# A change to a kernel

A Trainium2 kernel in raw Bass. Each change is traced through the code before it is run; then its result is given, and at the end why.

## The inputs

The reference program's inputs, by name, type and shape:

~~~text
x: float32 [4, 512, 256]
ctx_1024: float32 [4, 512, 256]
g_xattn: float32 [2]
g_ffn: float32 [2]
L0_ffn_gate_w: float32 [32, 256]
L0_ffn_expert_gate: float32 [32, 128, 256]
L0_ffn_expert_up: float32 [32, 128, 256]
L0_ffn_expert_down: float32 [32, 256, 128]
L0_ffn_shared_gate_w: float32 [128, 256]
L0_ffn_shared_up_w: float32 [128, 256]
L0_ffn_shared_down_w: float32 [256, 128]
L1_xattn_w_sim: float32 [768]
L1_xattn_b_sim: float32 [1]
L1_xattn_W_qv: float32 [1024, 256]
L1_xattn_b_qv: float32 [256]
L1_ffn_gate_w: float32 [8, 256]
L1_ffn_gate_bias: float32 [8]
L1_ffn_w1: float32 [8, 256, 256]
L1_ffn_w3: float32 [8, 256, 256]
L1_ffn_w2: float32 [8, 256, 256]
L1_ffn_sw1: float32 [512, 256]
L1_ffn_sw3: float32 [512, 256]
L1_ffn_sw2: float32 [256, 512]
~~~

## The kernel

This version passes the check below. Parts that the changes do not touch are left out, as marked.

~~~python
from contextlib import ExitStack
import concourse.bass as bass
from concourse import mybir
P = 128
BATCH, SEQ, DIM = 4, 512, 256
TOKENS = BATCH * SEQ
TILES = TOKENS // P
TPB = SEQ // P
CH = DIM // P
HEADS, HD = 16, 16
PAIRS = HEADS // 2
BAND = 64
WIN = P + 2 * BAND
KCOLS = TOKENS + 2 * BAND
KPIECES = ((0, P + WIN), (P + WIN, P + WIN + 896), (P + WIN + 896, KCOLS))
VGROUPS = ((0, 5), (5, 9), (9, 13), (13, 17))
VTILES = TILES + 1
VW = 3 * HD + 1
MASKED = -1e9
# ... lines 20 to 23 left out
E1, TOP1 = 8, 2
SH0, SH1 = 1, 4
NB0 = SH0 + E0
NB1 = SH1 + 2 * E1
# ... lines 28 to 36 left out
def f32(ap):
    return ap.bitcast(F32)
def late(t, n):
    return not isinstance(t, int) or t >= n
def gated_xattn_moe_kernel(nc, x_in, kt_in, v_in, ctx_in, ctxt_in, consts_in, gates_in, rw0_in, w0_in,
                           wsim_in, w1row_in, bsim_in, wqv_in, bqv_in, rw1_in, rbias1_in, w1_in, out):
    ctx = ExitStack()
    with ctx:
        def sb(name, shape, dt, scope=ctx):
            return scope.enter_context(nc.sbuf_tensor(name, shape, dt))
        def sem(name):
            return ctx.enter_context(nc.semaphore(name))
        bank = [ctx.enter_context(nc.psum_tensor(f"bank{i}", [P, 512], F32)) for i in range(8)]
        x = sb("x", [P, TILES, DIM], F32)
        consts = sb("consts", [P, P + 2 + TPB * WIN], F32)
        ident = consts[:, 0:P]
        head_mask = consts[:, P:P + 2]
        band_f32 = consts[:, P + 2:P + 2 + TPB * WIN]
        gates = sb("gates", [P, 4], F32)
# ... lines 56 to 62 left out
        kst = sb("kst", [P, PAIRS, KCOLS], F32R, a0)
        kraw = sb("kraw", [P, 2, 896], F32, a0)
        khl0 = sb("khl0", [P, 2, 2, P + WIN], F32R, a0)
        khl1 = sb("khl1", [P, 2, 2, 896], F32R, a0)
        v3 = sb("v3", [P, VTILES, HEADS, VW], BF16, a0)
        vraw = sb("vraw", [P, 2, 5, DIM], F32, a0)
# ... lines 69 to 82 left out
        xn = sb("xn", [P, TILES, DIM], F32)
# ... lines 84 to 93 left out
        cw = sb("cw", [P, TILES, NB0], F32, rt)
        rraw = sb("rraw", [P, CH, E0], F32, rt)
        rwhl = sb("rwhl", [P, CH, 2 * E0], F32R, rt)
        rbias = sb("rbias", [P, E1], F32, rt)
# ... lines 98 to 111 left out
        a1 = ExitStack()
        craw = sb("craw", [P, CH, SEQ], F32, a1)
        ctxh = sb("ctxh", [P, CH, SEQ], F32R, a1)
        ctxl = sb("ctxl", [P, CH, SEQ], F32R, a1)
# ... lines 116 to 124 stand in the diff
        prob1 = sb("prob1", [P, TPB, SEQ], F32, a1)
        p1th = sb("p1th", [P, TPB, SEQ], F32R, a1)
        p1tl = sb("p1tl", [P, TPB, SEQ], F32R, a1)
        hqh = sb("hqh", [P, CH, SEQ], F32R, a1)
        hql = sb("hql", [P, CH, SEQ], F32R, a1)
        prod = sb("prod", [P, CH, SEQ], F32, a1)
        prodh = sb("prodh", [P, CH, SEQ], F32R, a1)
        prodl = sb("prodl", [P, CH, SEQ], F32R, a1)
# ... lines 133 to 157 left out
        s_const = sem("const_loaded")
        s_bandf = sem("band_loaded")
        s_gates = sem("gates_loaded")
        s_x = [sem(f"x_loaded{b}") for b in range(BATCH)]
        s_kraw = sem("kraw_loaded")
        s_vraw = [sem(f"vraw_loaded{i}") for i in range(2)]
# ... lines 164 to 166 left out
        s_ln = [sem(f"ln_stats{i}") for i in range(4)]
        s_lnp = [sem(f"ln_rsqrt{i}") for i in range(4)]
        s_fill = sem("pool_filled")
        s_khi = sem("k_hi")
        s_klo = sem("k_lo")
        s_kst0 = [sem(f"k_stacked0_{g}_") for g in range(4)]
        s_kst = [None] + [sem(f"k_stacked{i}") for i in (1, 2)]
        s_va = sem("v_parts_act")
        s_vd = sem("v_parts_dve")
# ... lines 176 to 183 left out
        s_pt = sem("probs_transposed")
        s_pth = sem("pt_hi")
        s_ptl = sem("pt_lo")
        s_pv = sem("pv_done")
# ... lines 188 to 190 left out
        s_xa = sem("x_attended")
# ... lines 192 to 218 left out
        moe = [Moe(0), Moe(1)]
# ... lines 220 to 223 left out
        s_out = sem("out_stored")
        block = ctx.enter_context(nc.Block())
        UNITS = TILES * PAIRS
# ... lines 227 to 247 left out
        def attention_tensor(pe):
            pe.wait_ge(s_const, 16)
            for h in range(2):
                q_transpose(pe, 0, h, 0, bank[TURN_BANKS[2 + h]])
            def step(t, k, par, last):
                u = 8 * t + k
                if not last:
# ... lines 255 to 259 left out
                    if isinstance(t, int) and t == 0 and k % 2 == 0:
                        pe.wait_ge(s_kst0[k // 2], 64)
                    bank_free(pe, t, S_TURN[k])
                    sp = s_bank(k, par)
# ... lines 264 to 285 left out
                if late(u, 5):
# ... lines 287 to 289 left out
                    if kk == 0 or kk == 4:
                        if late(tt, 1):
                            pe.wait_ge(s_o, 2 * (2 * (tt - 1) + kk // 4 + 1))
                        if isinstance(t, int) and t == 0:
                            pe.wait_ge(s_fill, 2)
                            pe.wait_ge(s_vd, 2)
# ... lines 296 to 308 left out
                    mm.then_inc(s_pv, 1)
# ... lines 310 to 312 left out
            for piece in (1, 2):
                pe.wait_ge(s_kst[piece], 256)
            pe.wait_ge(s_vd, 2 * len(VGROUPS))
            pe.wait_ge(s_band, BATCH)
# ... lines 317 to 325 left out
        def q_stack(act, t, h, src):
# ... lines 327 to 329 left out
            nc.scalar.activation(qst[:, 4 * h:4 * h + 4, :], src[:, :].rearrange("p (a b) -> p a b", a=4),
                                 ACT.Copy).then_inc(s_qst, 1)
# ... lines 332 to 334 left out
        def k_hi(s):
            raw, parts = k_parts(s)
            nc.scalar.wait_ge(s_kraw, 16 * (s + 1))
            if s == 2:
                nc.scalar.wait_ge(s_kst[1], 256)
            nc.scalar.activation(parts[:, 0], raw, ACT.Copy).then_inc(s_khi, 1)
# ... lines 341 to 346 left out
        def v_act(g, j):
            if j == 0:
                nc.scalar.wait_ge(s_vraw[g % 2], 16 * (g // 2 + 1))
            else:
                nc.scalar.wait_ge(s_vd, 2 * g + 1)
            nc.scalar.activation(v_part(g, j), v_raw(g), ACT.Copy).then_inc(s_va, 1)
        def v_dve(g, j):
            nc.vector.wait_ge(s_va, 2 * g + j + 1)
            if j == 0:
                nc.vector.tensor_tensor(v_raw(g), v_raw(g), v_part(g, 0), ALU.subtract).then_inc(s_vd, 1)
            else:
                nc.vector.tensor_tensor(v_part(g, 2), v_raw(g), v_part(g, 1), ALU.subtract).then_inc(s_vd, 1)
        EARLY = {0: ("v", 0, 1), 2: ("v", 1, 0), 4: ("v", 1, 1), 5: ("v", 2, 0), 7: ("v", 2, 1), 8: ("k", 2, 0),
                 10: ("v", 3, 0), 12: ("v", 3, 1)}
        def attention_scalar(act):
            k_hi(0)
            act.wait_ge(s_gates, 16)
            nc.scalar.activation(tg[:, :], gates[:, :], ACT.Tanh).then_inc(s_tg, 1)
# ... lines 365 to 368 left out
            def step(t, k, par, last):
                u = 8 * t + k
                if late(u, 3) and not (isinstance(u, int) and u - 3 >= UNITS):
                    act.wait_ge(s_pt, u - 2)
                    if late(u, 7):
                        act.wait_ge(s_pv, u - 6)
                    nc.scalar.activation(pth[:, (k + 1) % 4], bank[2 + (k + 1) % 2][:, :].rearrange("p (a b) -> p a b", a=2),
                                         ACT.Copy).then_inc(s_pth, 1)
# ... lines 377 to 405 left out
        def attention_vector(dve):
# ... lines 407 to 416 left out
            def k_lo(s):
                raw, parts = k_parts(s)
                dve.wait_ge(s_khi, s + 1)
                nc.vector.tensor_tensor(parts[:, 1], raw, f32(parts[:, 0]), ALU.subtract).then_inc(s_klo, 1)
            def o_sum(t, h):
                n = 2 * t + h
                dve.wait_ge(s_pv, 8 * t + 4 * h + 4)
                if late(t, 1):
                    dve.wait_ge(s_xa, n - 1)
                ov = bank[6 + h][:, 0:8 * VW].rearrange("p (a b) -> p a b", a=8)
# ... lines 427 to 431 left out
            ln_stats(dve, 0, 0)
# ... lines 433 to 435 left out
            dve.wait_ge(s_bandf, 16)
            nc.vector.tensor_copy(band[:, 0:TPB, :], band_f32.rearrange("p (t w) -> p t w", t=TPB)).then_inc(s_band, 1)
# ... lines 438 to 441 left out
            def step(t, k, par, last):
                u = 8 * t + k
                if not last:
# ... lines 445 to 455 left out
                    if isinstance(t, int) and u in (7, 10, 12):
                        ln_stats(dve, 0, {7: 1, 10: 2, 12: 3}[u])
                if late(u, 4) and not (isinstance(u, int) and u - 4 >= UNITS):
                    dve.wait_ge(s_pth, u - 3)
                    nc.vector.tensor_tensor(ptl[:, k % 4], bank[2 + k % 2][:, :].rearrange("p (a b) -> p a b", a=2),
# ... lines 461 to 466 left out
            dve.wait_ge(s_lnp[0], 2 * BATCH)
            with dve.Fori(0, (TILES - 4) // 4) as i:
                for j in range(4):
                    for k in range(PAIRS):
                        step(4 * i + 2 + j, k, j % 2, False)
# ... lines 472 to 479 stand in the diff
            def q_lo(t, par):
                pool.wait_ge(s_qn, 2 * t + 2)
                full = qf[:, par].rearrange("p (a b) -> p a b", a=PAIRS).unsqueeze(2).broadcast_to([P, PAIRS, 2, 32])
                nc.gpsimd.tensor_tensor(qn[:, par, :, 2:4], full, f32(qn[:, par, :, 0:2]), ALU.subtract).then_inc(s_ql, 1)
            def q_mask(t, par, h):
# ... lines 485 to 488 left out
                for hh in range(2):
                    m = head_mask[:, hh:hh + 1].unsqueeze(2).broadcast_to([P, 4, P])
                    nc.gpsimd.tensor_tensor(qm[:, par, hh, pairs], f32(qst[:, pairs, :]), m, ALU.mult).then_inc(s_qm, 1)
            def x_update(t, h):
                n = 2 * t + h
                pool.wait_ge(s_o, 2 * n + 2)
                nc.gpsimd.tensor_tensor(osum[:, h], osum[:, h],
                                        rdeng[:, h, :].unsqueeze(2).broadcast_to([P, PAIRS, HD]),
# ... lines 497 to 502 left out
                nc.gpsimd.tensor_tensor(xt, xt, osum[:, h].rearrange("p a b -> p (a b)"), ALU.add).then_inc(s_xa, 1)
            def tile(t, par):
# ... lines 505 to 509 left out
                if isinstance(t, int) and t == 1:
                    ln_rsqrt(pool, 0, 1)
                    ln_rsqrt(pool, 0, 2)
                if late(t, 1):
                    x_update(t - 1, 1)
                if isinstance(t, int) and t == 1:
                    ln_rsqrt(pool, 0, 3)
# ... lines 517 to 519 left out
            ln_rsqrt(pool, 0, 0)
            pool.wait_ge(s_const, 16)
# ... lines 522 to 526 left out
            pool.wait_ge(s_bandf, 16)
            for b in range(1, BATCH):
                nc.gpsimd.tensor_copy(band[:, TPB * b:TPB * b + TPB, :],
                                      band_f32.rearrange("p (t w) -> p t w", t=TPB)).then_inc(s_band, 1)
# ... lines 531 to 539 left out
        def ln_stats(dve, n, b):
            if n == 0:
                dve.wait_ge(s_x[b], 16)
            for t in range(TPB * b, TPB * b + TPB):
                op = nc.vector.bn_stats(stats[:, t, :], x[:, t, :])
            op.then_inc(s_ln[n], 1)
            dve.wait_ge(s_ln[n], 2 * b + 1)
            for t in range(TPB * b, TPB * b + TPB):
                op = nc.vector.bn_aggr(meanvar[:, t, :], stats[:, t, :])
            op.then_inc(s_ln[n], 1)
        def ln_rsqrt(pool, n, b):
            ts = slice(TPB * b, TPB * b + TPB)
            pool.wait_ge(s_ln[n], 2 * b + 2)
            nc.gpsimd.tensor_scalar(varp[:, ts], meanvar[:, ts, 1], EPS, None, ALU.add).then_inc(s_lnp[n], 1)
            pool.wait_ge(s_lnp[n], 2 * b + 1)
            nc.gpsimd.tensor_tensor(rstd[:, ts], varp[:, ts], minus_half[:, :], ALU.pow).then_inc(s_lnp[n], 1)
        def ln_norm(dve, n, b, ready):
            dve.wait_ge(s_lnp[n], 2 * b + 2)
            for t in range(TPB * b, TPB * b + TPB):
                op = nc.vector.tensor_scalar(xn[:, t, :], x[:, t, :], meanvar[:, t, 0:1], rstd[:, t:t + 1],
                                             ALU.subtract, ALU.mult)
            op.then_inc(ready, 1)
        def moe_prep_tensor(pe, L, m):
            ne = (E0, E1)[L]
            def transposes(b):
                pe.wait_ge(m.xn, b + 1)
                if b >= 2:
                    pe.wait_ge(m.xl, 2 * (b - 1))
                for c in range(CH):
                    for j in range(TPB):
                        mm = pe.transpose(bank[2 * (b % 2) + c][:, j * P:(j + 1) * P],
                                          xn[:, TPB * b + j, c * P:(c + 1) * P], ident)
                    mm.then_inc(m.tr, 1)
# ... lines 573 to 589 left out
        def moe_tensor(pe, L, m, nb):
# ... lines 591 to 609 left out
            def down(v, b, par):
# ... lines 611 to 614 left out
                if late(v, 3):
                    pe.wait_ge(m.acc, v - 2)
# ... lines 617 to 639 left out
        def moe_scalar(act, L, m, nb):
            def weights_hi(e, par, loaded):
# ... lines 642 to 644 left out
                nc.scalar.activation(wh[:, par], wraw[:, par], ACT.Copy).then_inc(m.whi, 1)
            def step(v, b):
# ... lines 647 to 650 left out
                nc.scalar.activation(sil[:, vp], bank[vp][:, :], ACT.Silu).then_inc(m.sil, 1)
# ... lines 652 to 654 left out
                nc.scalar.activation(hidh[:, vp], hid[:, vp], ACT.Copy).then_inc(m.hh, 1)
# ... lines 656 to 669 left out
        def moe_vector(dve, L, m, nb, routing):
            def add(v, e, b):
                vp = b % 2
                dve.wait_ge(m.y, v + 1)
                if late(v, 4):
                    dve.wait_ge(m.acc, v - 3)
# ... lines 676 to 681 left out
                op.then_inc(m.acc, 1)
            def step(v, e, b):
# ... lines 684 to 688 left out
                nc.vector.tensor_tensor(hid[:, vp], sil[:, vp], bank[2 + vp][:, :], ALU.mult).then_inc(m.h, 1)
# ... lines 690 to 698 left out
            with dve.Fori(1, (nb - 1) // 2) as i:
# ... lines 700 to 702 left out
            for e in range(2 * ((nb - 1) // 2), nb):
                for b in range(4):
                    step(4 * e + b, e, b)
            add(4 * nb - 1, nb - 1, 3)
        def moe_pool(pool, L, m, nb):
# ... lines 708 to 710 left out
            with pool.Fori(0, nb // 2) as i:
                for par in range(2):
                    low(2 * i + par, par)
            if nb % 2:
                low(nb - 1, 0)
        def moe_sync(sp, L, m, nb, w_in):
            wv = w_in.rearrange("e p c -> p e c")
            def load(e, par):
                if late(e, 2):
                    sp.wait_ge(m.wlo, e - 1)
                src = wv[:, e, :] if isinstance(e, int) else wv[:, bass.ds(e, 1), :]
                sp.dma_start(wraw[:, par], src).then_inc(m.wload[par], 16)
            load(0, 0)
            load(1, 1)
            with sp.Fori(1, nb // 2) as i:
                load(2 * i, 0)
                load(2 * i + 1, 1)
            if nb % 2:
                load(nb - 1, 0)
# ... lines 730 to 745 stand in the diff
                    cols = slice(b * SEQ, (b + 1) * SEQ)
                    nc.vector.tensor_tensor(xl[:, c, cols], bank[2 * (b % 2) + c][:, :], f32(xh[:, c, cols]),
                                            ALU.subtract).then_inc(m.xl, 1)
        def moe_prep_scalar(act, L, m):
            ne = (E0, E1)[L]
            act.wait_ge(m.rload, 16 + 16 * L)
            nc.scalar.activation(rwhl[:, :, 0:ne], rraw[:, :, 0:ne], ACT.Copy).then_inc(m.rhi, 1)
            for b in range(BATCH):
                for c in range(CH):
                    act.wait_ge(m.tr, 2 * b + c + 1)
                    nc.scalar.activation(xh[:, c, b * SEQ:(b + 1) * SEQ], bank[2 * (b % 2) + c][:, :],
                                         ACT.Copy).then_inc(m.xh, 1)
            act.wait_ge(m.lg, BATCH)
            for h in range(2):
                lv = bank[4 + h][:, 0:8 * 2 * ne].rearrange("p (t e) -> p t e", t=8)
                op = nc.scalar.activation(lgl[:, 8 * h:8 * h + 8, 0:ne], lv[:, :, ne:2 * ne], ACT.Copy)
# ... lines 762 to 779 left out
        def logits_sum(dve, link, m, ne):
            dve.wait_ge(m.lgl, 1)
            for h in range(2):
                lv = bank[4 + h][:, 0:8 * 2 * ne].rearrange("p (t e) -> p t e", t=8)
# ... lines 784 to 787 left out
        def over_experts(v, n):
            return v.unsqueeze(2).broadcast_to([P, TILES, n])
# ... lines 790 to 824 left out
        def route1_vector(dve, m):
# ... lines 826 to 840 left out
            def weights():
                link(nc.vector.tensor_scalar(cmp[:, :, :], rank[:, :, :], float(TOP1) - 0.5, None, ALU.is_lt))
                link(nc.vector.tensor_tensor(selw[:, :, 0:E1], cmp[:, :, :], sc[:, :, 0:E1], ALU.mult))
                link(nc.vector.tensor_scalar(selw[:, :, 0:E1], selw[:, :, 0:E1], tg[:, 3:4], None, ALU.mult))
            def spread():
                link(nc.vector.tensor_copy(cw[:, :, SH1:NB1].rearrange("p t (e k) -> p t e k", k=2),
                                           selw[:, :, 0:E1].unsqueeze(3).broadcast_to([P, TILES, E1, 2])))
            return softmax, order, weights, spread
        def route1_scalar(act, m):
            act.wait_ge(m.rs, 2)
            nc.scalar.activation(rep[:, :, 0:E1], msc[:, :, 0:E1], ACT.Exp).then_inc(m.ra, 1)
        A = s_a1
        def sync_a1(sp):
            sp.wait_ge(moe[0].acc, 4 * NB0)
            for b in range(BATCH):
                if b:
                    sp.wait_ge(A["clo"], b)
                sp.dma_start(craw[:, :, :], ctxt_in[:, :, b * SEQ:(b + 1) * SEQ]).then_inc(A["ctx_t"], 16)
                if b:
                    sp.wait_ge(A["tlo"], b)
                sp.dma_start(traw[:, :, :], ctx_in[:, b * TPB:(b + 1) * TPB, :]).then_inc(A["ctx"], 16)
                if b == 0:
                    sp.dma_start(wsim[:, :, :], wsim_in).then_inc(A["par"], 16)
                    sp.dma_start(w1row[:, :], w1row_in.broadcast_to([P, DIM])).then_inc(A["par"], 16)
                    sp.dma_start(bsim[:, :], bsim_in.broadcast_to([P, 1])).then_inc(A["par"], 16)
                    sp.dma_start(bqv[:, :], bqv_in.broadcast_to([P, DIM])).then_inc(A["par"], 16)
                    sp.dma_start(wqv[:, :, :], wqv_in).then_inc(A["wq"], 16)
        def tensor_a1(pe):
            def transposes(b):
                pe.wait_ge(A["xn"], b + 1)
                if b >= 1:
                    pe.wait_ge(A["a"], 2 * b)
                if b >= 2:
                    pe.wait_ge(A["hbc"], b - 1)
                for c in range(CH):
                    for j in range(TPB):
                        mm = pe.transpose(bank[2 + c][:, j * P:(j + 1) * P], xn[:, TPB * b + j, c * P:(c + 1) * P],
                                          ident)
                    mm.then_inc(A["tr"], 1)
            def scores(b):
                pe.wait_ge(A["alo"], b + 1)
                pe.wait_ge(A["clo"], b + 1)
                for j in range(TPB):
                    if 4 * b + j >= 2:
                        pe.wait_ge(A["p"], 4 * b + j - 1)
                    k = 0
                    for c in range(CH):
                        for ap_, cp in ((aench, ctxh), (aench, ctxl), (aencl, ctxh)):
                            mm = pe.matmul(bank[j % 2][:, :], ap_[:, c, j * P:(j + 1) * P], cp[:, c, :],
# ... lines 890 to 898 stand in the diff
                        pe.wait_ge(A["x"], 4 * b)
                    for j in range(TPB):
                        mm = pe.transpose(bank[4 + jc % 2][:, j * P:(j + 1) * P], prob1[:, j, jc * P:(jc + 1) * P],
                                          ident)
                    mm.then_inc(A["pt"], 1)
            def context_bar(b):
                pe.wait_ge(A["batt"], b + 1)
                if b + 1 < BATCH:
                    pe.wait_ge(A["a"], 2 * b + 4)
                for c in range(CH):
                    for j in range(TPB):
                        mm = pe.matmul(bank[2][:, c:c + 1], xn[:, TPB * b + j, c * P:(c + 1) * P], batt[:, j:j + 1],
                                       start=(j == 0), stop=(j == TPB - 1))
                mm.then_inc(A["hb"], 1)
            def attended(b):
                pe.wait_ge(A["tlo"], b + 1)
                if b:
                    pe.wait_ge(A["prod"], 2 * b)
                for c in range(CH):
                    k = 0
                    for jc in range(TPB):
                        if c == 0:
                            pe.wait_ge(A["ptl"], 4 * b + jc + 1)
                        for tp, pp in ((tokh, p1th), (tokh, p1tl), (tokl, p1th)):
                            mm = pe.matmul(bank[6 + c][:, :], tp[:, jc, c * P:(c + 1) * P], pp[:, jc, :],
                                           start=(k == 0), stop=(k == 11))
                            k += 1
                    mm.then_inc(A["hq"], 1)
            def output(b):
# ... lines 928 to 934 stand in the diff
                            if g == 0 and j0:
                                pe.wait_ge(A["x"], 4 * b + j - 1)
                            k = 0
                            for c in range(CH):
                                for fp, wp in ((fh, wqh), (fh, wql), (fl, wqh)):
                                    mm = pe.matmul(bank[4 + j % 2][:, 0:DIM], fp[:, c, j * P:(j + 1) * P],
                                                   wp[:, CH * g + c, :], start=(g == 0 and k == 0),
                                                   stop=(g == 2 and k == 5))
                                    k += 1
                            if g == 2:
# ... lines 945 to 968 stand in the diff
                    act.wait_ge(A["a"], 2 * b + c + 1)
                    nc.scalar.activation(aench[:, c, :], aenc[:, c, :], ACT.Copy).then_inc(A["ahi"], 1)
            def context(b):
                act.wait_ge(A["ctx_t"], 16 * b + 16)
                if b:
                    act.wait_ge(A["sim"], 4 * b)
                nc.scalar.activation(ctxh[:, :, :], craw[:, :, :], ACT.Copy).then_inc(A["chi"], 1)
            def tokens(b):
# ... lines 977 to 979 left out
                nc.scalar.activation(tokh[:, :, :], traw[:, :, :], ACT.Copy).then_inc(A["thi"], 1)
            def softmax(b):
                if b:
                    act.wait_ge(A["pt"], 4 * b)
                for j in range(TPB):
# ... lines 985 to 1007 stand in the diff
            context(0)
            encoder(0)
            tokens(0)
# ... lines 1011 to 1026 stand in the diff
                    dve.wait_ge(A["msim"], b)
                for j in range(TPB):
                    if 4 * b + j:
                        dve.wait_ge(A["r"], 4 * b + j)
                    nc.vector.tensor_tensor_reduce(out=junk[:, :], in0=xn[:, TPB * b + j, :], in1=w1row[:, :], scale=1.0,
                                                   scalar=bsim[:, 0:1], op0=ALU.mult, op1=ALU.add,
                                                   accum_out=rterm[:, j:j + 1]).then_inc(A["r"], 1)
            def encoder(b):
                if b:
                    dve.wait_ge(A["alo"], b)
                for c in range(CH):
                    dve.wait_ge(A["enc"], 2 * b + c + 1)
                    nc.vector.tensor_scalar(aenc[:, c, :], bank[2 + c][:, :], wsim[:, 1, c:c + 1], wsim[:, 0, c:c + 1],
                                            ALU.mult, ALU.add).then_inc(A["a"], 1)
                dve.wait_ge(A["ahi"], 2 * b + 2)
                nc.vector.tensor_tensor(aencl[:, :, :], aenc[:, :, :], f32(aench[:, :, :]),
                                        ALU.subtract).then_inc(A["alo"], 1)
            def maxima(b):
                for j in range(TPB):
                    dve.wait_ge(A["sim"], 4 * b + j + 1)
                    nc.vector.tensor_reduce(nm1[:, j:j + 1], bank[j % 2][:, :], AX_X, ALU.max,
# ... lines 1048 to 1062 left out
                dve.wait_ge(A["gmx"], b + 1)
                nc.vector.tensor_scalar(ngmx1[:, :], gmx1[:, :], -1.0, None, ALU.mult).then_inc(A["ngmx"], 1)
            def row_softmax(b):
                dve.wait_ge(A["ebt"], b + 1)
# ... lines 1067 to 1078 stand in the diff
                for c in range(CH):
# ... lines 1080 to 1091 stand in the diff
                for c in range(CH):
                    dve.wait_ge(A["prh"], 2 * b + c + 1)
                    nc.vector.tensor_tensor(prodl[:, c, :], prod[:, c, :], f32(prodh[:, c, :]),
                                            ALU.subtract).then_inc(A["prl"], 1)
            def residual(b):
                dve.wait_ge(A["xb"], TPB * (b + 1))
                for j in range(TPB):
                    t = TPB * b + j
                    dve.wait_ge(A["o"], t + 1)
                    nc.vector.scalar_tensor_tensor(out=x[:, t, :], in0=bank[4 + j % 2][:, 0:DIM], scalar=tg[:, 1:2],
                                                   in1=x[:, t, :], op0=ALU.mult, op1=ALU.add).then_inc(A["x"], 1)
            ln_stats(dve, 2, 0)
            ln_stats(dve, 2, 1)
            ln_norm(dve, 2, 0, A["xn"])
            dve.wait_ge(A["par"], 64)
            nc.vector.tensor_scalar(bqvg[:, :], bqv[:, :], tg[:, 1:2], None, ALU.mult).then_inc(A["bq"], 1)
            encoder(0)
# ... lines 1109 to 1143 stand in the diff
                nc.gpsimd.tensor_tensor(tokl[:, :, :], traw[:, :, :], f32(tokh[:, :, :]), ALU.subtract).then_inc(A["tlo"], 1)
            def add_bias(b):
# ... lines 1146 to 1228 stand in the diff
            moe_prep_tensor(pe, 0, moe[0])
            moe_tensor(pe, 0, moe[0], NB0)
            tensor_a1(pe)
            moe_prep_tensor(pe, 1, moe[1])
            moe_tensor(pe, 1, moe[1], NB1)
        @block.scalar
        def _(act):
            attention_scalar(act)
            moe_prep_scalar(act, 0, moe[0])
            route0_scalar(act, moe[0])
            moe_scalar(act, 0, moe[0], NB0)
            scalar_a1(act)
            moe_prep_scalar(act, 1, moe[1])
            route1_scalar(act, moe[1])
            moe_scalar(act, 1, moe[1], NB1)
        @block.vector
        def _(dve):
            attention_vector(dve)
            dve.wait_ge(s_xa, 2 * TILES)
            moe_prep_vector(dve, 0, moe[0])
            moe_vector(dve, 0, moe[0], NB0, route0_vector(dve, moe[0]))
            dve.wait_ge(moe[0].acc, 4 * NB0)
            vector_a1(dve)
            dve.wait_ge(A["x"], TILES)
            moe_prep_vector(dve, 1, moe[1])
            moe_vector(dve, 1, moe[1], NB1, route1_vector(dve, moe[1]))
        @block.gpsimd
        def _(pool):
            attention_pool(pool)
            for L, m, nb in ((0, moe[0], NB0), (1, moe[1], NB1)):
                if L == 1:
                    pool_a1(pool)
                for b in range(BATCH):
                    ln_rsqrt(pool, 1 + 2 * L, b)
                moe_pool(pool, L, m, nb)
# ... lines 1264 to 1269 left out
def kernel(**inputs):
# ... lines 1271 to 1287 left out
    consts = np.concatenate([np.eye(P), head] + [np.where(m, 0.0, MASKED) for m in masks], 1).astype(f)
# ... lines 1289 to 1308 left out
~~~

## The check

Each version is built for the chip and then run in the instruction-level simulator with its race detector on. The run must end, and the outputs must be finite and agree with the reference within bounds. A version can fail by a data race, a semaphore race, a deadlock, NaN or inf, wrong values, a read of memory that it has not written, or a refusal by the build. The simulator fills memory that was never written with NaN and refuses most reads of bytes that still belong to an earlier tile.

## Change 1, to the kernel above

~~~diff
--- before.py
+++ after.py
@@ -116,9 +116,9 @@
         traw = sb("traw", [P, TPB, DIM], F32, a1)
         tokh = sb("tokh", [P, TPB, DIM], F32R, a1)
         tokl = sb("tokl", [P, TPB, DIM], F32R, a1)
-        enc = sb("enc", [P, 2, CH, SEQ], F32, a1)
-        ench = sb("ench", [P, 2, CH, SEQ], F32R, a1)
-        encl = sb("encl", [P, 2, CH, SEQ], F32R, a1)
+        enc = sb("enc", [P, 3, CH, SEQ], F32, a1)
+        ench = sb("ench", [P, 3, CH, SEQ], F32R, a1)
+        encl = sb("encl", [P, 3, CH, SEQ], F32R, a1)
         aenc = sb("aenc", [P, CH, SEQ], F32, a1)
         aench = sb("aench", [P, CH, SEQ], F32R, a1)
         aencl = sb("aencl", [P, CH, SEQ], F32R, a1)
@@ -472,8 +472,11 @@
             for t in (TILES - 2, TILES - 1):
                 for k in range(PAIRS):
                     step(t, k, t % 2, False)
+            dve.wait_ge(s_xa, 2 * (TILES - TPB))
             for k in range(6):
                 step(TILES, k, 0, True)
+                if 2 <= k <= 4:
+                    ln_stats(dve, 1, k - 2)
         def attention_pool(pool):
             nc.gpsimd.memset(minus_half[:, :], -0.5).then_inc(s_fill, 1)
             nc.gpsimd.memset(v3[:, :, :, 3 * HD:VW], 1.0).then_inc(s_fill, 1)
@@ -730,16 +733,14 @@
         def moe_prep_vector(dve, L, m):
             n = 1 + 2 * L
             ne = (E0, E1)[L]
-            ln_stats(dve, n, 0)
-            ln_stats(dve, n, 1)
-            ln_norm(dve, n, 0, m.xn)
+            if L == 0:
+                ln_norm(dve, n, 0, m.xn)
+            ln_stats(dve, n, BATCH - 1)
             dve.wait_ge(m.rhi, 1)
             nc.vector.tensor_tensor(rwhl[:, :, ne:2 * ne], rraw[:, :, 0:ne], f32(rwhl[:, :, 0:ne]),
                                     ALU.subtract).then_inc(m.rlo, 1)
             for b in range(BATCH):
-                if b + 2 < BATCH:
-                    ln_stats(dve, n, b + 2)
-                if b + 1 < BATCH:
+                if b + 1 < BATCH and (L == 0 or b + 1 == BATCH - 1):
                     ln_norm(dve, n, b + 1, m.xn)
                 for c in range(CH):
                     dve.wait_ge(m.xh, 2 * b + c + 1)
@@ -890,9 +891,9 @@
                                            start=(k == 0), stop=(k == 5))
                             k += 1
                     mm.then_inc(A["sim"], 1)
-            def probs_transposed(b):
+            def probs_transposed(b, chunks):
                 pe.wait_ge(A["pn"], 4 * b + 4)
-                for jc in range(TPB):
+                for jc in chunks:
                     if jc >= 2:
                         pe.wait_ge(A["ptl"], 4 * b + jc - 1)
                     elif b:
@@ -928,7 +929,7 @@
                 pe.wait_ge(A["elo"], b + 1)
                 pe.wait_ge(A["wlo"], b + 1)
                 for j0 in (0, 2):
-                    for g, (fh, fl) in enumerate(((ench[:, b % 2], encl[:, b % 2]), (hqh, hql), (prodh, prodl))):
+                    for g, (fh, fl) in enumerate(((ench[:, b % 3], encl[:, b % 3]), (hqh, hql), (prodh, prodl))):
                         if g and j0 == 0:
                             pe.wait_ge(A["hql" if g == 1 else "prl"], 2 * b + 2)
                         for j in (j0, j0 + 1):
@@ -945,24 +946,26 @@
                                 mm.then_inc(A["o"], 1)
             transposes(0)
             scores(0)
+            transposes(1)
             for b in range(BATCH):
-                if b + 1 < BATCH:
-                    transposes(b + 1)
-                probs_transposed(b)
+                probs_transposed(b, (0, 1))
+                context_bar(b)
+                probs_transposed(b, (2, 3))
                 if b + 1 < BATCH:
                     scores(b + 1)
-                context_bar(b)
+                if b + 2 < BATCH:
+                    transposes(b + 2)
                 attended(b)
                 output(b)
         def scalar_a1(act):
             def encoder(b):
-                if b >= 2:
-                    act.wait_ge(A["o"], 4 * (b - 1))
-                    act.wait_ge(A["prod"], 2 * (b - 1))
+                if b >= 3:
+                    act.wait_ge(A["o"], 4 * (b - 2))
+                    act.wait_ge(A["prod"], 2 * (b - 2))
                 for c in range(CH):
                     act.wait_ge(A["tr"], 2 * b + c + 1)
-                    nc.scalar.activation(ench[:, b % 2, c, :], bank[2 + c][:, :], ACT.Copy).then_inc(A["ehi"], 1)
-                    nc.scalar.activation(enc[:, b % 2, c, :], bank[2 + c][:, :], ACT.Copy).then_inc(A["enc"], 1)
+                    nc.scalar.activation(ench[:, b % 3, c, :], bank[2 + c][:, :], ACT.Copy).then_inc(A["ehi"], 1)
+                    nc.scalar.activation(enc[:, b % 3, c, :], bank[2 + c][:, :], ACT.Copy).then_inc(A["enc"], 1)
                 if b:
                     act.wait_ge(A["sim"], 4 * b)
                 for c in range(CH):
@@ -985,23 +988,26 @@
                     act.wait_ge(A["nm"], 4 * b + j + 1)
                     nc.scalar.activation(prob1[:, j, :], bank[j % 2][:, :], ACT.Exp, bias=nm1[:, j:j + 1],
                                          accum_out=den1[:, j:j + 1]).then_inc(A["p"], 1)
+            def row_exp(b):
                 act.wait_ge(A["ngmx"], b + 1)
                 nc.scalar.activation(eb[:, :], msim[:, :], ACT.Exp, bias=ngmx1[:, :],
                                      accum_out=ebs[:, :]).then_inc(A["eb"], 1)
-            def probs_high(b):
-                if b:
+            def probs_high(b, chunks):
+                if b and 0 in chunks:
                     act.wait_ge(A["hq"], 2 * b)
-                for jc in range(TPB):
+                for jc in chunks:
                     act.wait_ge(A["pt"], 4 * b + jc + 1)
                     nc.scalar.activation(p1th[:, jc, :], bank[4 + jc % 2][:, :], ACT.Copy).then_inc(A["pth"], 1)
-            def features(b):
+            def weights_high(b):
                 act.wait_ge(A["w14"], b + 1)
                 if b:
                     act.wait_ge(A["o"], 4 * b)
                 nc.scalar.activation(wqh[:, 0:CH, :], w14[:, :, :], ACT.Copy).then_inc(A["whi"], 1)
+            def attended_high(b):
                 for c in range(CH):
                     act.wait_ge(A["hq"], 2 * b + c + 1)
                     nc.scalar.activation(hqh[:, c, :], bank[6 + c][:, :], ACT.Copy).then_inc(A["hqh"], 1)
+            def product_high(b):
                 for c in range(CH):
                     act.wait_ge(A["prod"], 2 * b + c + 1)
                     nc.scalar.activation(prodh[:, c, :], prod[:, c, :], ACT.Copy).then_inc(A["prh"], 1)
@@ -1011,16 +1017,25 @@
             act.wait_ge(A["wq"], 16)
             nc.scalar.activation(wqh[:, CH:3 * CH, :], wqv[:, CH:3 * CH, :], ACT.Copy).then_inc(A["wqs"], 1)
             softmax(0)
+            context(1)
+            row_exp(0)
+            encoder(1)
             for b in range(BATCH):
-                if b + 1 < BATCH:
-                    encoder(b + 1)
-                    context(b + 1)
-                probs_high(b)
+                probs_high(b, (0, 1))
+                weights_high(b)
+                probs_high(b, (2, 3))
                 if b + 1 < BATCH:
                     softmax(b + 1)
-                features(b)
+                if b + 2 < BATCH:
+                    context(b + 2)
+                attended_high(b)
+                if b + 1 < BATCH:
+                    row_exp(b + 1)
+                product_high(b)
                 if b + 1 < BATCH:
                     tokens(b + 1)
+                if b + 2 < BATCH:
+                    encoder(b + 2)
         def vector_a1(dve):
             def row_terms(b):
                 if b:
@@ -1067,12 +1082,12 @@
                 nc.vector.reciprocal(ebr[:, :], ebt[:, :]).then_inc(A["ebr"], 1)
                 dve.wait_ge(A["ebr"], b + 1)
                 nc.vector.tensor_scalar(batt[:, :], eb[:, :], ebr[:, 0:1], None, ALU.mult).then_inc(A["batt"], 1)
-            def probs_low(b):
-                for jc in range(TPB):
+            def probs_low(b, chunks):
+                for jc in chunks:
                     dve.wait_ge(A["pth"], 4 * b + jc + 1)
                     nc.vector.tensor_tensor(p1tl[:, jc, :], bank[4 + jc % 2][:, :], f32(p1th[:, jc, :]),
                                             ALU.subtract).then_inc(A["ptl"], 1)
-            def features(b):
+            def weights_by_bar(b):
                 dve.wait_ge(A["hb"], b + 1)
                 nc.vector.tensor_copy(hbar[:, :], bank[2][:, 0:CH]).then_inc(A["hbc"], 1)
                 dve.wait_ge(A["hbc"], b + 1)
@@ -1080,12 +1095,14 @@
                     op = nc.vector.scalar_tensor_tensor(out=w14[:, c, :], in0=wqv[:, 3 * CH + c, :], scalar=hbar[:, c:c + 1],
                                                         in1=wqv[:, c, :], op0=ALU.mult, op1=ALU.add)
                 op.then_inc(A["w14"], 1)
+            def weights_low(b):
                 dve.wait_ge(A["whi"], b + 1)
                 nc.vector.tensor_tensor(wql[:, 0:CH, :], w14[:, :, :], f32(wqh[:, 0:CH, :]),
                                         ALU.subtract).then_inc(A["wlo"], 1)
+            def features(b):
                 for c in range(CH):
                     dve.wait_ge(A["hqh"], 2 * b + c + 1)
-                    nc.vector.tensor_tensor(prod[:, c, :], enc[:, b % 2, c, :], bank[6 + c][:, :],
+                    nc.vector.tensor_tensor(prod[:, c, :], enc[:, b % 3, c, :], bank[6 + c][:, :],
                                             ALU.mult).then_inc(A["prod"], 1)
                     nc.vector.tensor_tensor(hql[:, c, :], bank[6 + c][:, :], f32(hqh[:, c, :]),
                                             ALU.subtract).then_inc(A["hql"], 1)
@@ -1109,35 +1126,48 @@
             dve.wait_ge(A["xn"], 1)
             row_terms(0)
             ln_norm(dve, 2, 1, A["xn"])
+            ln_stats(dve, 2, 2)
             maxima(0)
             normalised(0)
+            encoder(1)
             dve.wait_ge(A["wqs"], 1)
             nc.vector.tensor_tensor(wql[:, CH:3 * CH, :], wqv[:, CH:3 * CH, :], f32(wqh[:, CH:3 * CH, :]),
                                     ALU.subtract).then_inc(A["wq2"], 1)
             row_softmax(0)
+            ln_norm(dve, 2, 2, A["xn"])
+            row_terms(1)
             for b in range(BATCH):
-                if b + 1 < BATCH:
-                    encoder(b + 1)
-                    dve.wait_ge(A["xn"], b + 2)
-                    row_terms(b + 1)
-                probs_low(b)
-                if b + 2 < BATCH:
-                    ln_stats(dve, 2, b + 2)
+                probs_low(b, (0, 1))
+                weights_by_bar(b)
+                probs_low(b, (2, 3))
+                weights_low(b)
                 if b + 1 < BATCH:
                     maxima(b + 1)
                     normalised(b + 1)
+                if b + 3 < BATCH:
+                    ln_stats(dve, 2, b + 3)
                 features(b)
                 if b + 1 < BATCH:
                     row_softmax(b + 1)
+                if b + 3 < BATCH:
+                    ln_norm(dve, 2, b + 3, A["xn"])
                 if b + 2 < BATCH:
-                    ln_norm(dve, 2, b + 2, A["xn"])
+                    encoder(b + 2)
+                    dve.wait_ge(A["xn"], b + 3)
+                    row_terms(b + 2)
+                if b == BATCH - 1:
+                    for other in range(b):
+                        ln_stats(dve, 3, other)
+                    for other in range(b):
+                        ln_norm(dve, 3, other, moe[1].xn)
                 residual(b)
         def pool_a1(pool):
-            def low_parts(b):
+            def context_low(b):
                 pool.wait_ge(A["chi"], b + 1)
                 nc.gpsimd.tensor_tensor(ctxl[:, :, :], craw[:, :, :], f32(ctxh[:, :, :]), ALU.subtract).then_inc(A["clo"], 1)
+            def encoder_low(b):
                 pool.wait_ge(A["enc"], 2 * b + 2)
-                nc.gpsimd.tensor_tensor(encl[:, b % 2], enc[:, b % 2], f32(ench[:, b % 2]),
+                nc.gpsimd.tensor_tensor(encl[:, b % 3], enc[:, b % 3], f32(ench[:, b % 3]),
                                         ALU.subtract).then_inc(A["elo"], 1)
             def token_low(b):
                 pool.wait_ge(A["thi"], b + 1)
@@ -1146,83 +1176,40 @@
                 pool.wait_ge(A["xn"], b + 1)
                 for t in range(TPB * b, TPB * b + TPB):
                     nc.gpsimd.tensor_tensor(x[:, t, :], x[:, t, :], bqvg[:, :], ALU.add).then_inc(A["xb"], 1)
-            def row_sums(b):
+            def row_max(b):
                 pool.wait_ge(A["mx"], b + 1)
                 nc.gpsimd.partition_all_reduce(gmx1[:, :], mx1[:, :], P, RMAX).then_inc(A["gmx"], 1)
+            def row_sum(b):
                 pool.wait_ge(A["eb"], b + 1)
                 nc.gpsimd.partition_all_reduce(ebt[:, :], ebs[:, :], P, RADD).then_inc(A["ebt"], 1)
             ln_rsqrt(pool, 2, 0)
             ln_rsqrt(pool, 2, 1)
-            low_parts(0)
+            context_low(0)
+            encoder_low(0)
             pool.wait_ge(A["bq"], 1)
             add_bias(0)
-            row_sums(0)
+            ln_rsqrt(pool, 2, 2)
+            row_max(0)
             token_low(0)
+            row_sum(0)
+            context_low(1)
+            encoder_low(1)
+            add_bias(1)
             for b in range(BATCH):
                 if b + 1 < BATCH:
-                    low_parts(b + 1)
-                    add_bias(b + 1)
+                    row_max(b + 1)
+                if b + 3 < BATCH:
+                    ln_rsqrt(pool, 2, b + 3)
                 if b + 2 < BATCH:
-                    ln_rsqrt(pool, 2, b + 2)
+                    context_low(b + 2)
                 if b + 1 < BATCH:
-                    row_sums(b + 1)
+                    row_sum(b + 1)
+                if b + 2 < BATCH:
+                    add_bias(b + 2)
+                if b + 1 < BATCH:
                     token_low(b + 1)
-        @block.sync
-        def _(sp):
-            def load_keys(s):
-                if s >= 1:
-                    sp.wait_ge(s_klo, s)
-                a, b = KPIECES[s]
-                sp.dma_start(kraw[:, :, 0:b - a], kt_in[:, :, a:b]).then_inc(s_kraw, 16)
-            def load_values(g):
-                if g >= 2:
-                    sp.wait_ge(s_vd, 2 * g - 2)
-                a, b = VGROUPS[g]
-                sp.dma_start(vraw[:, g % 2, 0:b - a, :], v_in[:, a:b, :]).then_inc(s_vraw[g % 2], 16)
-            def load_x(b):
-                sp.dma_start(x[:, b * TPB:(b + 1) * TPB, :], x_in[:, b * TPB:(b + 1) * TPB, :]).then_inc(s_x[b], 16)
-            def stack_keys(s):
-                sp.wait_ge(s_klo, s + 1)
-                a, b = KPIECES[s]
-                parts = khl1 if s else khl0
-                for g in range(4):
-                    for r, part in enumerate((0, 1, 1, 0)):
-                        sp.dma_start(kst[32 * r:32 * r + 32, 2 * g:2 * g + 2, a:b].bitcast(F32),
-                                     parts[32 * g:32 * g + 32, part].bitcast(F32)).then_inc(s_kst[s] or s_kst0[g], 16)
-            load_x(0)
-            load_keys(0)
-            sp.dma_start(consts[:, 0:P + 2], consts_in[:, 0:P + 2]).then_inc(s_const, 16)
-            sp.dma_start(band_f32, consts_in[:, P + 2:]).then_inc(s_bandf, 16)
-            load_values(0)
-            sp.dma_start(gates[:, :], gates_in.broadcast_to([P, 4])).then_inc(s_gates, 16)
-            load_keys(1)
-            stack_keys(0)
-            load_values(1)
-            load_x(1)
-            load_values(2)
-            load_keys(2)
-            stack_keys(1)
-            load_x(2)
-            load_x(3)
-            load_values(3)
-            stack_keys(2)
-            for L, (nb, w_in, rw_in) in enumerate(((NB0, w0_in, rw0_in), (NB1, w1_in, rw1_in))):
-                m = moe[L]
-                if L == 0:
-                    sp.wait_ge(s_xa, 2 * TILES)
-                    sp.wait_ge(s_pv, UNITS)
-                    sp.dma_start(rraw[:, :, :], rw_in).then_inc(m.rload, 16)
-                else:
-                    sp.wait_ge(A["x"], TILES)
-                    sp.dma_start(rraw[:, :, 0:E1], rw_in).then_inc(m.rload, 16)
-                    sp.dma_start(rbias[:, :], rbias1_in.broadcast_to([P, E1])).then_inc(m.rload, 16)
-                moe_sync(sp, L, m, nb, w_in)
-                if L == 0:
-                    sync_a1(sp)
-            for b in range(BATCH):
-                sp.wait_ge(moe[1].acc, 4 * (NB1 - 1) + b + 1)
-                sp.dma_start(out[:, b * TPB:(b + 1) * TPB, :], x[:, b * TPB:(b + 1) * TPB, :]).then_inc(s_out, 16)
-            sp.wait_ge(s_out, 16 * BATCH)
+                if b + 2 < BATCH:
+                    encoder_low(b + 2)
         @block.tensor
         def _(pe):
             attention_tensor(pe)
~~~

### Trace

1. Hunks in order.
 - 116: `enc`, `ench`, `encl` grow from 2 to 3 slots.
 - 472: the attention tail of the vector engine gains `dve.wait_ge(s_xa, 2 * (TILES - TPB))` and `ln_stats(dve, 1, 0..2)`, which touch `stats`, `meanvar` and `s_ln[1]`.
 - 730: `moe_prep_vector` keeps only the stats of batch 3; for L=1 it keeps only the norm of batch 3.
 - 890 and 928: `probs_transposed` takes chunks; `output` indexes `b % 3`.
 - 945: tensor order changes, with `transposes` two ahead (banks 2, 3) and `context_bar` (bank 2) between the halves.
 - 945 to 1011, scalar: `encoder` is guarded from b >= 3, `softmax` and `features` are split, and the order is new.
 - 1067 to 1109, vector: `probs_low` and `features` are split, the order is new, and `ln_stats`/`ln_norm` of n=3 move into the last trip.
 - 1109 and 1146, pool: `low_parts` and `row_sums` are split, with a new order.
 - 1146 also deletes everything from `@block.sync` to `sp.wait_ge(s_out, 16 * BATCH)`; the next retained line is `@block.tensor`.

2. Slots. Each `enc`-type slot is CH*SEQ*4 = 2*512*4 = 4096 bytes per partition, so three tensors add 12288 bytes. The allocations around them are partly left out, so no total can be formed. Reuse: `encoder(3)` writes slot 0 and waits `A["o"] >= 4` and `A["prod"] >= 2`, which are the ends of `output(0)` and of the products of batch 0. The pool's `encl` read and write of batch 0 precede `elo`, which `output(0)` waited on. The slot reuse is ordered.

3. Attention tail. Does the 24 on `s_xa` get met? `x_update(t, h)` increments once per half tile, so 24 is tiles 0 to 11, which are exactly batches 0 to 2. At step (16, 2) the pool needs `s_o` values only up to tile 11, produced trips earlier. The new stats read updated `x`. For n=1, `s_ln[1]` goes 1, 2, ..., 6 in the tail and 7, 8 in `moe_prep_vector` with `BATCH - 1`. The pool's `ln_rsqrt(pool, 1, b)` waits 2, 4, 6, 8. The counts agree. Whether an attention reader of `meanvar` for tiles 0 to 11 is still open rests on left-out lines.

4. Tensor order against bank 2. Trip 0: `context_bar(0)` waits `batt >= 1` and `a >= 4`. The vector engine now runs `encoder(1)` before `row_softmax(0)`, and its input `enc` of batch 1 comes from scalar `encoder(1)`, which waits `tr` 3 and 4 from `transposes(1)`, placed before the loop. Scalar `row_exp(0)` stands before `encoder(1)` and waits `ngmx` 1, which comes from `normalised(0)`, itself before vector `encoder(1)`. There is no cycle. `transposes(2)` waits `a >= 4` and `hbc >= 1`; `hbc` 1 comes from `weights_by_bar(0)` in trip 0. Closed.

5. Middle trip b=1. `transposes(3)` waits `xn >= 4`. That is `ln_norm(dve, 2, 3)` in vector trip 0, after `features(0)`, which needs `hqh` from scalar `attended_high(0)` and so `hq` from `attended(0)` of trip 0. Pool `ln_rsqrt(pool, 2, 3)` follows `row_max(1)`, fed by `mx` from `normalised(1)` or its neighbourhood, which comes before `ln_stats(dve, 2, 3)`. Ordered without a loop.

6. Last trip b=3. `ln_norm(dve, 3, 0..2)` waits `s_lnp[3]`, incremented by the pool after `pool_a1`. The final pool trip has every body guarded off, and its last real waits (`row_max(3)`, `row_sum(3)`, `token_low(3)`) do not depend on `residual(3)`. `residual(3)` may therefore stand behind it. `moe_prep_vector` at L=1 then adds only batch 3, making `moe[1].xn` reach 4. The counts hold.

7. The deleted block. Is it added back elsewhere? Every `+` line of the last hunk belongs to `pool_a1`. The previous hunks hold no `+` line with `sp.` or `@block.sync`. Offsets agree too: hunk 1109 grows by 13, from +17 to +30, and 1146+30 = 1176. No unprinted hunk lies between them. After the last hunk the file is unchanged, and the printed part shows `@block.tensor`, `@block.scalar`, `@block.vector` and `@block.gpsimd`. `moe_sync` and `sync_a1` are still defined as functions, but their printed callers stood only in the deleted body. Lines 1264 to 1269 are left out and unchanged, so the moved code is not there; the old file held its sync block at the deleted place.

8. What waits on those loads? The printed increments of `s_x[b]`, `s_kraw`, `s_const`, `s_bandf`, `s_gates`, `s_vraw` and `s_kst0` are `.then_inc` on `sp.dma_start` calls in `load_x`, `load_keys`, `load_values`, `stack_keys` and the body, all deleted. All start at 0.
 - Tensor: its first instruction is `pe.wait_ge(s_const, 16)`; value 0.
 - Scalar: `k_hi(0)` does `nc.scalar.wait_ge(s_kraw, 16 * (s + 1))`, i.e. 16; value 0.
 - Vector: `ln_stats(dve, 0, 0)` does `dve.wait_ge(s_x[b], 16)`; value 0. If a left-out line comes earlier it does not change this wait.
 - Pool: the memsets run, then `ln_rsqrt(pool, 0, 0)` waits `s_ln[0] >= 2`, incremented only behind the vector's stuck wait.
 No engine gets past its first input. The Trainium skill's page on debugging hangs lists an unsatisfiable semaphore wait as a usual cause of such a stop.

9. Could another fault be met before? Python name lookup is sound: the removed local functions had callers only in the removed body. Uninitialised reads would need an engine to pass its wait, and none does. As for a data race, only the pool's fills run, and they write different tensors. `out` is never stored, but the run does not end to be compared. A refusal for space from the extra 12 KiB is possible, yet no printed total shows it.

10. Weighing. The reordering of the second part holds on the lines traced. The certain fault on every schedule is that the whole program of the sync engine is gone, so no input DMA is ever issued and tensor, scalar, vector and pool stop at their first load-dependent wait. The forecast is a hang at the start of the run, with a space refusal as a weak alternative.

Verdict before the run: it deadlocks (chance of passing: 3 in 100).

### Result

The version deadlocked.

~~~text
DeadlockException: Deadlock detected!
simulate(): machine quiescent with 41 timeline(s) still parked — deadlock:
  core 0 I-4545: parked on SemWait { wait: SyncWait { sync_type: semaphore, id: 107, ant_name: Some("kraw_loaded"), wait_mode: sem_ge_imm, wait_value: Some(16), wait_reg: None }, receive_overhead_ns: 8 }
  core 0 I-53: parked on SemWait { wait: SyncWait { sync_type: semaphore, id: 100, ant_name: Some("const_loaded"), wait_mode: sem_ge_imm, wait_value: Some(16), wait_reg: None }, receive_overhead_ns: 12 }
  core 0 I-5848: parked on SemWait { wait: SyncWait { sync_type: semaphore, id: 103, ant_name: Some("x_loaded0"), wait_mode: sem_ge_imm, wait_value: Some(16), wait_reg: None }, receive_overhead_ns: 7 }
[cut]
~~~

## Trying a fix

Steps 7 and 8 of the trace found this: `kraw_loaded`, `const_loaded` and `x_loaded0` are parked at 16 because change 1 deleted `@block.sync`, which issues their loads. The message is cut after these three waits. The repair must supply that program again, at its old place before `@block.tensor`.

~~~diff
--- before.py
+++ after.py
@@ -1211,4 +1211,60 @@
                 if b + 2 < BATCH:
                     encoder_low(b + 2)
+        @block.sync
+        def _(sp):
+            def load_keys(s):
+                if s >= 1:
+                    sp.wait_ge(s_klo, s)
+                a, b = KPIECES[s]
+                sp.dma_start(kraw[:, :, 0:b - a], kt_in[:, :, a:b]).then_inc(s_kraw, 16)
+            def load_values(g):
+                if g >= 2:
+                    sp.wait_ge(s_vd, 2 * g - 2)
+                a, b = VGROUPS[g]
+                sp.dma_start(vraw[:, g % 2, 0:b - a, :], v_in[:, a:b, :]).then_inc(s_vraw[g % 2], 16)
+            def load_x(b):
+                sp.dma_start(x[:, b * TPB:(b + 1) * TPB, :], x_in[:, b * TPB:(b + 1) * TPB, :]).then_inc(s_x[b], 16)
+            def stack_keys(s):
+                sp.wait_ge(s_klo, s + 1)
+                a, b = KPIECES[s]
+                parts = khl1 if s else khl0
+                for g in range(4):
+                    for r, part in enumerate((0, 1, 1, 0)):
+                        sp.dma_start(kst[32 * r:32 * r + 32, 2 * g:2 * g + 2, a:b].bitcast(F32),
+                                     parts[32 * g:32 * g + 32, part].bitcast(F32)).then_inc(s_kst[s] or s_kst0[g], 16)
+            load_x(0)
+            load_keys(0)
+            sp.dma_start(consts[:, 0:P + 2], consts_in[:, 0:P + 2]).then_inc(s_const, 16)
+            sp.dma_start(band_f32, consts_in[:, P + 2:]).then_inc(s_bandf, 16)
+            load_values(0)
+            sp.dma_start(gates[:, :], gates_in.broadcast_to([P, 4])).then_inc(s_gates, 16)
+            load_keys(1)
+            stack_keys(0)
+            load_values(1)
+            load_x(1)
+            load_values(2)
+            load_keys(2)
+            stack_keys(1)
+            load_x(2)
+            load_x(3)
+            load_values(3)
+            stack_keys(2)
+            for L, (nb, w_in, rw_in) in enumerate(((NB0, w0_in, rw0_in), (NB1, w1_in, rw1_in))):
+                m = moe[L]
+                if L == 0:
+                    sp.wait_ge(s_xa, 2 * TILES)
+                    sp.wait_ge(s_pv, UNITS)
+                    sp.dma_start(rraw[:, :, :], rw_in).then_inc(m.rload, 16)
+                else:
+                    sp.wait_ge(A["x"], TILES)
+                    sp.dma_start(rraw[:, :, 0:E1], rw_in).then_inc(m.rload, 16)
+                    sp.dma_start(rbias[:, :], rbias1_in.broadcast_to([P, E1])).then_inc(m.rload, 16)
+                moe_sync(sp, L, m, nb, w_in)
+                if L == 0:
+                    sync_a1(sp)
+            for b in range(BATCH):
+                sp.wait_ge(moe[1].acc, 4 * (NB1 - 1) + b + 1)
+                sp.dma_start(out[:, b * TPB:(b + 1) * TPB, :], x[:, b * TPB:(b + 1) * TPB, :]).then_inc(s_out, 16)
+            sp.wait_ge(s_out, 16 * BATCH)
         @block.tensor
         def _(pe):
~~~

The restored block issues every input load, the weight loads, `sync_a1` and the stores of `out`, so the parked waits can end. The build already accepted the third slots. The new order now runs for the first time; its printed waits on `hbc`, `a`, `clo`, `tlo`, `o` and `x` close without a cycle. A race resting on left-out attention or softmax lines remains the main risk, smaller than the likelihood of a pass. Chance of passing: 87 in 100.

The patched version passed the check.

The pass confirms that the missing sync program was the fault, and that the new order and the third slots pass the check together; the patched version was not run on a chip. No hunk was tested alone, so none is proven separately. The patch cures the fault with the waits the kernel had before, adds no order elsewhere, and gives up only the deletion, none of the reordering.

## Why change 1 failed

The deciding rule comes from the code: a `wait_ge` on a semaphore that starts at 0 passes only once issued instructions have raised it to its count. Before the change the sync engine's program did that for the input loads, and it was the only printed caller of `moe_sync` and `sync_a1`. A chip would hang too: the debugging page names unsatisfiable semaphore waits as a cause of hangs.

The trace in hindsight. The forecast was right. Step 7 decided it, by searching the added lines for `@block.sync` and recounting the offsets (17 + 13 = 30, 1146 + 30 = 1176). Step 8 named the same three waits as the message.

Step 3 misplaces a wait: "At step (16, 2) the pool needs" is false, because `dve.wait_ge(s_xa, 2 * (TILES - TPB))` stands before step (16, 0); the value 24 and tiles 0 to 11 hold.

Step 4 also calls `enc` of batch 1 the input of the vector's `encoder(1)`. That function waits on the semaphore `A["enc"]` but reads `bank[2 + c]`, not `enc`; the order it derives holds.

Step 4's source of `ngmx` 1, `normalised(0)`, and step 5's source of `mx` rest on left-out lines, as does step 3's open question on `meanvar`. The patched version keeps the reordering and the third `enc` slot, so it settles the space doubt, and the check found no deadlock or race there.

To carry over. When a diff removes lines of an engine's program, check that their work reappears among the added lines or is no longer needed. For each removed instruction that increments a semaphore, such as a DMA, list the waits that its increment served.
